# A change to a kernel

A Trainium2 kernel in raw Bass. Each change is traced through the code before it is run; then its result is given, and at the end why.

## The inputs

From the reference program:

~~~python
kernel_name = 'mk_prb_d1_jaxref_r4_4b6281'
~~~

The reference program's inputs, by name, type and shape:

~~~text
L0_attn_hidden_states: float32 [1, 2048, 512]
L0_attn_in_proj_w: float32 [2048, 512]
L0_attn_conv_w: float32 [1024, 4]
L0_attn_conv_b: float32 [1024]
L0_attn_x_proj_w: float32 [64, 1024]
L0_attn_dt_proj_w: float32 [1024, 32]
L0_attn_dt_proj_b: float32 [1024]
L0_attn_A: float32 [1024, 16]
L0_attn_D: float32 [1024]
L0_attn_out_proj_w: float32 [512, 1024]
L0_ffn_gate_w: float32 [64, 512]
L0_ffn_w_gate: float32 [64, 512, 352]
L0_ffn_w_up: float32 [64, 512, 352]
L0_ffn_w_down: float32 [64, 352, 512]
L0_ffn_sw_gate: float32 [512, 704]
L0_ffn_sw_up: float32 [512, 704]
L0_ffn_sw_down: float32 [704, 512]
~~~

## The kernel

This version passes the check below. Parts that the changes do not touch are left out, as marked.

~~~python
from contextlib import ExitStack
import concourse.bass as bass
from concourse import mybir
F32 = mybir.dt.float32
I32 = mybir.dt.int32
U32 = mybir.dt.uint32
ALU = mybir.AluOpType
ACT = mybir.ActivationFunctionType
AX = mybir.AxisListType.X
P = 128
T, H = 2048, 512
KH = H // P
CH = 512
NCH = T // CH
TJ = CH // P
DI, NS, RANK, TAPS = 1024, 16, 32, 4
ND = DI // P
STEPS = NCH * ND
E, TOPK, CAP, I = 64, 6, 64, 352
NP = E // 2
ISH = 704
NI = (ISH + P - 1) // P
ITAIL = ISH - (NI - 1) * P
IK = [(0, 128), (128, 128), (256, 96)]
XS = H + E
ROWS = T + CAP
GS = 2
NG = NS // GS
EPS = 1e-5
GATHER_AT, SCATTER_AT = 1, 4
assert NP == STEPS
def stage1(nc, io, keep):
    with ExitStack() as ctx:
        def sb(name, shape, dt=F32):
            return ctx.enter_context(nc.sbuf_tensor(name, shape, dt))
        def ps(name, shape):
            return ctx.enter_context(nc.psum_tensor(name, shape, F32))
        def sem(name):
            return ctx.enter_context(nc.semaphore(name))
# ... lines 40 to 70 left out
        V = sb("rank_T", [E, T])
# ... lines 72 to 78 left out
        xt = sb("conv_out", [P, ND, CH])
# ... lines 80 to 105 left out
        def _(sp):
            sp.dma_start(x[:, 0:TJ, :], io["x"][0:CH, :].rearrange("(j p) h -> p j h", p=P)).then_inc(s_x, 16)
            sp.dma_start(win[:, :, :], io["w_in_x"]).then_inc(s_w, 16)
            sp.dma_start(wgate[:, :, :], io["w_router"]).then_inc(s_w, 16)
            sp.dma_start(wxp[:, :, :], io["w_x_proj"]).then_inc(s_w, 16)
            sp.dma_start(cw[:, :, :], io["conv_w"]).then_inc(s_w, 16)
            sp.dma_start(cb[:, :], io["conv_b"]).then_inc(s_w, 16)
            sp.wait_ge(s_x, 16)
            sp.dma_start(x[:, TJ:, :], io["x"][CH:T, :].rearrange("(j p) h -> p j h", p=P)).then_inc(s_x, 16)
            sp.wait_ge(s_z, 1)
            sp.dma_start(io["xn_d"][T:ROWS, :], zero[0:CAP, :]).then_inc(s_zd, 16)
            sp.dma_start(io["xt_d"][STEPS], zero[:, 0:CH]).then_inc(s_zd, 16)
            sp.dma_start(io["ts_d"][NCH], zero[0:RANK, 0:CH]).then_inc(s_zd, 16)
            with sp.Fori(0, T // P) as n:
                sp.dma_start(io["moe_a"][bass.ds(n * P, P), :], zero[:, 0:H]).then_inc(s_zd, 16)
                sp.dma_start(io["moe_b"][bass.ds(n * P, P), :], zero[:, 0:H]).then_inc(s_zd, 16)
            with sp.Fori(0, NCH) as c:
                sp.wait_ge(s_sc, c + 1)
                sp.dma_start(xn_v[c], xs[:, :, :]).then_inc(s_xns, 16)
                sp.wait_ge(s_xt, ND * c + ND)
                sp.dma_start(io["xt_d"][0:STEPS].rearrange("(c d) p t -> c p d t", d=ND)[c], xt[:, :, :]).then_inc(s_xts, 16)
                sp.wait_ge(s_ssm, c + 1)
                sp.dma_start(io["ts_d"][c], ssm[0:RANK, bass.ds(c * CH, CH)]).then_inc(s_bcs, 16)
                sp.dma_start(io["bc_d"][:, bass.ds(c * CH, CH)], ssm[RANK:E, bass.ds(c * CH, CH)]).then_inc(s_bcs, 16)
            sp.wait_ge(s_zd, 16 * (3 + 2 * T // P))
            sp.wait_ge(s_xns, 16 * (NCH + 1))
            sp.wait_ge(s_xts, 16 * (NCH + 1))
            sp.wait_ge(s_bcs, 32 * NCH)
        @block.gpsimd
        def _(pool):
            pool.memset(zero[:, :], 0.0).then_inc(s_z, 1)
            pool.memset(ident[:, :], 0.0).then_inc(s_ident, 1)
            pool.memset(mhalf[:, :], -0.5).then_inc(s_const, 1)
            pool.wait_ge(s_ident, 1)
            pool.affine_select(out=ident[:, :], in_=ident[:, :], compare_op=ALU.not_equal, fill=1.0, base=0,
                               pattern=[[-1, P]], channel_multiplier=1).then_inc(s_ident, 1)
            pool.iota(eioi[:, :, :], [[0, TJ], [1, E]], base=0, channel_multiplier=0).then_inc(s_const, 1)
            pool.iota(tioi[:, :], [[-P, NCH * TJ]], base=T, channel_multiplier=-1).then_inc(s_const, 1)
            pool.iota(sioi[:, :], [[1, CAP]], base=0, channel_multiplier=0).then_inc(s_const, 1)
            pool.sem_inc(s_xns, 16)
            pool.sem_inc(s_xts, 16)
            pool.wait_ge(s_const, 1)
            with pool.Fori(0, NCH) as c:
                pool.wait_ge(s_var, c + 1)
                pool.tensor_tensor(rstd[:, :], vare[:, :], mhalf[:, :], ALU.pow).then_inc(s_rstd, 1)
        @block.vector
        def _(dve):
# ... lines 153 to 157 left out
            PRE, PER = 3, TJ + TJ + 1 + 1 + 1 + TJ + TJ + 1 + TOPK + 1 + ND * (TAPS - 2)
            with dve.Fori(0, NCH) as c:
                done = [0]
                def chain(ins):
                    done[0] += 1
                    return ins.then_inc(s_dve, 1)
                def settled(apart=False):
                    dve.wait_ge(s_dve, PER * c + (PRE + done[0]))
                    if apart:
                        dve.sem_inc(s_past, 1)
                settled()
                dve.wait_ge(s_x, 32)
                for j in range(TJ):
                    chain(dve.bn_stats(stats[:, j, :], x[:, bass.ds(c * TJ + j, 1), :].rearrange("p a h -> p (a h)")))
                settled(apart=True)
                for j in range(TJ):
# ... lines 174 to 178 left out
                for j in range(TJ):
                    dve.tensor_scalar(xs[:, j, 0:H], x[:, bass.ds(c * TJ + j, 1), :].rearrange("p a h -> p (a h)"),
                                      mv[:, j, 0:1], rstd[:, j:j + 1], ALU.subtract, ALU.mult).then_inc(s_xn, 1)
                def conv(d):
                    for k in range(TAPS - 1):
                        if k == 0:
                            dve.wait_ge(s_acc, ND * c + d + 1)
                        else:
                            settled()
                        ins = dve.scalar_tensor_tensor(acc[:, d % 2, :], xr[:, d, k:k + CH], cw[:, d, k:k + 1],
                                                       acc[:, d % 2, :], ALU.mult, ALU.add)
                        ins.then_inc(s_conv, 1) if k == TAPS - 2 else chain(ins)
                conv(0)
                conv(1)
# ... lines 193 to 203 left out
                dve.wait_ge(s_sc, c + 1)
                dve.sem_inc(s_past, 1)
                for j in range(TJ):
                    chain(dve.max(m8[:, j, :], xs[:, j, H:XS]))
# ... lines 208 to 220 left out
                dve.tensor_tensor(val[:, :, :], chosen[:, :, :],
                                  tio[:, bass.ds(c * TJ, TJ)].unsqueeze(2).to_broadcast([P, TJ, E]), ALU.mult).then_inc(s_val, 1)
                for d in range(3, ND):
                    conv(d)
# ... lines 225 to 240 left out
            dve.wait_ge(s_dve, base + n + 3)
            dve.tensor_copy(lid2[:, 0:CAP], lidx[0:NP, :]).then_inc(s_lid, 1)
            dve.tensor_copy(lid2[:, CAP:2 * CAP], lidx[NP:E, :]).then_inc(s_lid, 1)
            dve.wait_ge(s_lps2, 1)
            dve.tensor_copy(gidx[:, 0:NP], pL_gather).then_inc(s_idx, 1)
            dve.tensor_copy(gidx[:, NP:], pL_gather[:, 0:1]).then_inc(s_idx, 1)
            dve.tensor_copy(sidx[:, 1:], pL_scatter).then_inc(s_idx, 1)
            dve.tensor_copy(sidx[:, 0:1], pL_scatter[:, 0:1]).then_inc(s_idx, 1)
            dve.wait_ge(s_idx, 4)
        @block.scalar
        def _(act):
            act.wait_ge(s_w, 80)
            with act.Fori(0, NCH) as c:
                act.wait_ge(s_conv, ND * c + ND)
                act.activation(xr[:, :, 0:TAPS - 1], xr[:, :, CH:CH + TAPS - 1], ACT.Copy).then_inc(s_halo, 1)
                act.wait_ge(s_xT, c + 1)
                act.activation(xnT[:, :, bass.ds(c * CH, CH)], pT[:, :, :], ACT.Copy).then_inc(s_xnT, 1)
                act.wait_ge(s_lps, c + 1)
                act.activation(lT[:, :], pL[:, :], ACT.Copy).then_inc(s_lT, 1)
                act.wait_ge(s_halo, c + 1)
                act.wait_ge(s_xts, 16 * c + 16)
                def first_tap(d):
                    act.wait_ge(s_in, ND * c + d + 1)
                    act.activation(xr[:, d, TAPS - 1:], pIn[d % 2][:, :], ACT.Copy)
                    act.activation(acc[:, d % 2, :], pIn[d % 2][:, :], ACT.Identity, bias=cb[:, d:d + 1],
                                   scale=cw[:, d, TAPS - 1:TAPS]).then_inc(s_acc, 1)
                def silu(d):
                    act.wait_ge(s_conv, ND * c + (ND + d + 1))
                    act.activation(xt[:, d, :], acc[:, d % 2, :], ACT.Silu).then_inc(s_xt, 1)
                first_tap(0)
                first_tap(1)
                act.wait_ge(s_sh, c + 1)
                act.activation(ex[:, :, :], sh[:, :, :], ACT.Exp).then_inc(s_ex, 1)
                for d in range(2, ND):
                    silu(d - 2)
                    act.wait_ge(s_xt, ND * c + (d - 1))
                    first_tap(d)
                silu(ND - 2)
                silu(ND - 1)
                act.wait_ge(s_vps, c + 1)
                act.activation(V[:, bass.ds(c * CH, CH)], pV, ACT.Copy).then_inc(s_V, 1)
                act.wait_ge(s_sps, c + 1)
                act.activation(ssm[:, bass.ds(c * CH, CH)], pL[:, :], ACT.Copy).then_inc(s_ssm, 1)
        @block.tensor
        def _(pe):
            pe.wait_ge(s_ident, 2)
            pe.wait_ge(s_w, 80)
            with pe.Fori(0, NCH) as c:
                for j in range(TJ):
                    pe.wait_ge(s_xn, TJ * c + (j + 1))
                    for k in range(KH):
                        ins = pe.transpose(pT[:, k, j * P:(j + 1) * P], xs[:, j, k * P:(k + 1) * P], ident[:, :])
                ins.then_inc(s_xT, 1)
                pe.wait_ge(s_xnT, c + 1)
                pe.sem_inc(s_past, 1)
                for k in range(KH):
                    ins = pe.matmul(pL[:, :], wgate[:, k, :], xnT[:, k, bass.ds(c * CH, CH)], start=k == 0, stop=k == KH - 1)
                ins.then_inc(s_lps, 1)
                def in_proj(d):
                    if d >= 2:
                        pe.wait_ge(s_acc, ND * c + (d - 1))
                    for k in range(KH):
                        ins = pe.matmul(pIn[d % 2][:, :], win[:, k, d * P:(d + 1) * P], xnT[:, k, bass.ds(c * CH, CH)],
                                        start=k == 0, stop=k == KH - 1)
                    ins.then_inc(s_in, 1)
                in_proj(0)
                in_proj(1)
                pe.wait_ge(s_lT, c + 1)
                pe.sem_inc(s_past, 1)
                for j in range(TJ):
                    ins = pe.transpose(lg[:, j, :], lT[:, j * P:(j + 1) * P], ident[0:E, 0:E])
                ins.then_inc(s_lg, 1)
                for d in range(2, ND):
                    in_proj(d)
                pe.wait_ge(s_val, c + 1)
                pe.sem_inc(s_past, 1)
                for j in range(TJ):
                    ins = pe.transpose(pV[:, j * P:(j + 1) * P], val[:, j, :], ident[:, :])
                ins.then_inc(s_vps, 1)
                for d in range(ND):
                    pe.wait_ge(s_xt, ND * c + (d + 1))
                    pe.sem_inc(s_past, 1)
                    ins = pe.matmul(pL[:, :], wxp[:, d, :], xt[:, d, :], start=d == 0, stop=d == ND - 1)
                ins.then_inc(s_sps, 1)
                pe.wait_ge(s_V, c + 1)
                pe.wait_ge(s_ssm, c + 1)
            pe.wait_ge(s_lid, 2)
            pe.transpose(pL_gather, lid2[:, :], ident[0:NP, 0:NP])
            pe.transpose(pL_scatter, lidx[:, :], ident[0:E, 0:E]).then_inc(s_lps2, 1)
def stage2(nc, io, keep):
    with ExitStack() as ctx:
        def sb(name, shape, dt=F32):
            return ctx.enter_context(nc.sbuf_tensor(name, shape, dt))
        def ps(name, shape):
            return ctx.enter_context(nc.psum_tensor(name, shape, F32))
        def sem(name):
            return ctx.enter_context(nc.semaphore(name))
# ... lines 338 to 341 left out
        wu = sb("w_up_pair", [P, 2, KH, I])
        wd = sb("w_down_pair", [P, 2, len(IK), H])
        wz = sb("w_in_gate", [P, 2, KH, P])
        wdt = sb("w_dt", [RANK, 2, P])
        ts = sb("ts_tile", [RANK, 2, CH])
        xt = sb("xt_tile", [P, 2, CH])
        A = sb("A_par", [P, ND, NS])
        Dp = sb("D_par", [P, 2 * ND])
# ... lines 350 to 353 left out
        dbx = sb("dB_x", [P, 2, GS, CH])
        hc = sb("h_times_C", [P, 2, GS, CH])
        sz = sb("silu_gate", [P, CH])
        yd = sb("y_skip", [P, CH])
        gb = sb("y_gated", [P, 2, CH])
        carry = sb("state_carry", [P, ND + STEPS, NS])
        xg = sb("tokens_of_pair", [P, 2, XS])
        xgT = sb("tokens_T", [P, KH, P])
        sg = sb("silu_g", [P, I])
        hh = sb("expert_h", [P, I])
        hT = sb("expert_h_T", [P, len(IK), P])
        yo = sb("expert_y", [P, 2, H])
        wsc = sb("score_of_slot", [P, 2])
        gi = sb("gather_rows", [P, 2], I32)
        si = sb("scatter_rows", [CAP, 2, 2], I32)
        hps = ps("p_state", [P, 2, GS, CH])
        pY = ps("p_y", [P, CH])
        pG, pU = ps("p_g", [P, CH]), ps("p_u", [P, CH])
        pM = ps("p_misc", [P, CH])
        s_par = sem("params_loaded")
        s_tile = [sem(f"tile_loaded{u}") for u in range(2)]
        s_B = [sem(f"B_loaded{q}") for q in range(4)]
        s_C = [sem(f"C_loaded{q}") for q in range(4)]
        s_wg, s_wu, s_wd = sem("w_gate_loaded"), sem("w_up_loaded"), sem("w_down_loaded")
        s_xg = [sem(f"tokens_gathered{u}") for u in range(2)]
        s_yz = sem("zero_rows_set")
# ... lines 380 to 383 left out
        s_dbx, s_dA, s_scan, s_hc, s_sum, s_cry = (sem("dbx_ready"), sem("dA_ready"), sem("scan_done"), sem("hc_ready"),
                                                   sem("hc_summed"), sem("carry_saved"))
        s_xTps, s_xT, s_zps, s_sz, s_gps, s_ups, s_sg, s_hh, s_hTps, s_hT, s_yps, s_yo = (
            sem("tokensT_in_psum"), sem("tokensT_ready"), sem("gate_in_psum"), sem("silu_gate_ready"),
            sem("expert_g_in_psum"), sem("expert_u_in_psum"), sem("silu_g_ready"), sem("h_ready"), sem("hT_in_psum"), sem("hT_ready"),
            sem("expert_y_in_psum"), sem("expert_y_ready"))
        s_past = sem("wait_passed2")
        s_yd, s_g, s_gst, s_c0 = sem("y_skip_ready"), sem("gated_ready"), sem("gated_stored"), sem("carry_cleared")
        wg_v = io["w_gate"].rearrange("e (p k) i -> e p k i", k=KH)
        wu_v = io["w_up"].rearrange("e (p k) i -> e p k i", k=KH)
        block = ctx.enter_context(nc.Block())
        @block.sync
        def _(sp):
            sp.dma_start(A[:, :, :], io["A"]).then_inc(s_par, 16)
            sp.dma_start(Dp[:, :], io["D"]).then_inc(s_par, 16)
            sp.dma_start(dtb[:, :], io["dt_b"]).then_inc(s_par, 16)
            def load_tile(c, d):
                u = d % 2
                sp.dma_start(wdt[:, u, :], io["w_dt"][d]).then_inc(s_tile[u], 16)
                sp.dma_start(ts[:, u, :], io["ts_d"][c + d // ND]).then_inc(s_tile[u], 16)
                sp.dma_start(xt[:, u, :], io["xt_d"][ND * c + d]).then_inc(s_tile[u], 16)
                sp.dma_start(wz[:, u, :, :], io["w_in_g"][d]).then_inc(s_tile[u], 16)
            def load_bc(dst, first, c, q, s_q):
                rows = io["bc_d"][first + 4 * q:first + 4 * q + 4, bass.ds(c * CH, CH)]
                sp.dma_start(dst[:, 4 * q:4 * q + 4, :], rows.unsqueeze(0).to_broadcast([P, 4, CH])).then_inc(s_q[q], 16)
            load_tile(0, 0)
            sp.sem_inc(s_gst, 32)
            sp.sem_inc(s_wd, 64)
            with sp.Fori(0, NCH) as c:
                for d in range(ND):
                    i = ND * c + d
                    if d == 0:
                        for q in range(4):
                            sp.wait_ge(s_dbx, NG * ND * c + 2 * (q + 1))
                            load_bc(Bb, 0, c, q, s_B)
                            sp.wait_ge(s_hc, NG * ND * c + 2 * (q + 1))
                            load_bc(Cb, NS, c, q, s_C)
                    for w, w_v, s_used, s_loaded in ((wg, wg_v, s_gps, s_wg), (wu, wu_v, s_ups, s_wu)):
                        sp.wait_ge(s_used, i + 1)
                        for a in range(2):
                            sp.dma_start(w[:, a, :, :], w_v[i + NP * a]).then_inc(s_loaded, 16)
                    sp.wait_ge(s_g, i + 1)
                    sp.dma_start(io["g_d"][i], gb[:, 1 - d % 2, :]).then_inc(s_gst, 16)
                    load_tile(c, d + 1)
                    sp.wait_ge(s_yps, i + 1)
                    for a in range(2):
                        sp.dma_start(wd[:, a, 0:2, :], io["w_down"][i + NP * a][0:2 * P, :].rearrange("(m p) h -> p m h", p=P)).then_inc(s_wd, 16)
                        sp.dma_start(wd[0:I - 2 * P, a, 2, :], io["w_down"][i + NP * a][2 * P:I, :]).then_inc(s_wd, 16)
            sp.wait_ge(s_g, STEPS + 1)
            sp.dma_start(io["g_d"][STEPS], gb[:, 1, :]).then_inc(s_gst, 16)
            sp.wait_ge(s_gst, 16 * (STEPS + 3))
            sp.wait_ge(s_tile[0], 64 * (STEPS // 2 + 1))
        @block.gpsimd
        def _(pool):
            pool.sem_inc(s_dbx, NG)
            pool.memset(yo[:, :, :], 0.0).then_inc(s_yz, 1)
            pool.iota(si[:, :, :], [[0, 2], [0, 2]], base=T, channel_multiplier=1).then_inc(s_si, 1)
            pool.wait_ge(s_yz, 1)
            pool.dma_start(io["moe_a"][T:ROWS, :], yo[0:CAP, 0, :]).then_inc(s_sa, 16)
            pool.dma_start(io["moe_b"][T:ROWS, :], yo[0:CAP, 0, :]).then_inc(s_sb, 16)
            def gather(n, u):
                pool.tensor_copy(gi[:, u:u + 1], gidx[:, n:n + 1] if isinstance(n, int) else gidx[:, bass.ds(n, 1)]).then_inc(s_gi, 1)
                pool.wait_ge(s_gi, n + 1)
                pool.sem_inc(s_past, 1)
                pool.indirect_dma_start(xg[:, u, :], None, io["xn_d"],
                                        bass.IndirectOffsetOnAxis(ap=gi[:, u:u + 1].bitcast(U32), axis=0)).then_inc(s_xg[u], 16)
            def scatter(n, u, last=False):
                pool.wait_ge(s_yo, n + 1)
                pool.wait_ge(s_sa, 16 * n + 16)
                pool.wait_ge(s_sb, 16 * n + 16)
                if not last:
                    for a in range(2):
                        at = n + NP * a
                        col = sidx[:, at:at + 1] if isinstance(n, int) else sidx[:, bass.ds(at, 1)]
                        pool.tensor_copy(si[:, 1 - u, a:a + 1], col).then_inc(s_si, 1)
                pool.wait_ge(s_si, 2 * n + (1 if last else 3))
                pool.sem_inc(s_past, 1)
                for a, (acc, s_s) in enumerate(((io["moe_a"], s_sa), (io["moe_b"], s_sb))):
                    pool.indirect_dma_start(acc, bass.IndirectOffsetOnAxis(ap=si[:, u, a:a + 1].bitcast(U32), axis=0),
                                            yo[CAP * a:CAP * a + CAP, u, :], None, compute_op=ALU.add).then_inc(s_s, 16)
            gather(0, 0)
            with pool.Fori(0, NCH) as c:
                with pool.Fori(0, ND // 2) as j:
                    for u in range(2):
                        i = ND * c + (2 * j + u)
                        pool.wait_ge(s_dtx, i + 1)
                        for g in range(NG):
                            if g % 2 == 0:
                                pool.wait_ge(s_B[g // 2], 16 * c + 16)
                            pool.wait_ge(s_scan, NG * i + (g + 1))
                            pool.tensor_tensor(dbx[:, g % 2, :, :], dtx[:, u, :].unsqueeze(1).to_broadcast([P, GS, CH]),
                                               Bb[:, GS * g:GS * g + GS, :], ALU.mult).then_inc(s_dbx, 1)
                            if g == GATHER_AT:
                                pool.wait_ge(s_xT, i + 1)
                                gather(i + 1, 1 - u)
                            if g == SCATTER_AT:
                                scatter(i, u)
            scatter(STEPS, 0)
            scatter(STEPS + 1, 1, last=True)
            pool.wait_ge(s_sa, 16 * (STEPS + 3))
            pool.wait_ge(s_sb, 16 * (STEPS + 3))
        @block.vector
        def _(dve):
            dve.sem_inc(s_scan, 2)
            dve.sem_inc(s_hc, NG)
            dve.sem_inc(s_dt, 1)
            for t in (carry[:, :, :], hps[:, :, :, :], pY[:, :], pG[:, :], pU[:, :], wd[:, :, :, :], hT[:, :, :], wsc[:, :], xt[:, 1, :], sz[:, :]):
                dve.memset(t, 0.0).then_inc(s_c0, 1)
            dve.wait_ge(s_c0, 10)
            dve.wait_ge(s_par, 48)
            def next_dt(n, u, half):
                dve.wait_ge(s_zl, n + 1)
                dve.tensor_tensor(dt[:, u, :], zr[:, :], zl[:, :], ALU.add).then_inc(s_dt, 1)
                dve.wait_ge(s_dt, n + 2)
                dve.wait_ge(s_tile[u], 64 * half)
                dve.tensor_tensor(dtx[:, u, :], dt[:, u, :], xt[:, u, :], ALU.mult).then_inc(s_dtx, 1)
            def skip_and_gate(n, u, d):
                dve.wait_ge(s_sum, NG * n + 2)
                dve.scalar_tensor_tensor(yd[:, :], xt[:, u, :], Dp[:, d], pY[:, :], ALU.mult, ALU.add).then_inc(s_yd, 1)
                dve.wait_ge(s_yd, n + 1)
                dve.wait_ge(s_sz, n + 1)
                dve.wait_ge(s_gst, 16 * n + 16)
                dve.tensor_tensor(gb[:, u, :], yd[:, :], sz[:, :], ALU.mult).then_inc(s_g, 1)
            next_dt(0, 0, 1)
            with dve.Fori(0, NCH) as c:
                with dve.Fori(0, ND // 2) as j:
                    for u in range(2):
                        i = ND * c + (2 * j + u)
                        half = ND // 2 * c + (j + 1)
                        for g in range(NG):
                            dve.wait_ge(s_dA, NG * i + (g + 1))
                            dve.wait_ge(s_dbx, NG * i + (NG + g + 1))
                            for s in range(GS):
                                n = GS * g + s
                                ins = dve.tensor_tensor_scan(
                                    hps[:, g % 2, s, :], hps[:, g % 2, s, :], dbx[:, g % 2, s, :],
                                    carry[:, bass.ds(i, 1), n:n + 1].rearrange("p a b -> p (a b)"), ALU.mult, ALU.add)
                            ins.then_inc(s_scan, 1)
                            if g == 0:
                                skip_and_gate(i, 1 - u, bass.ds(2 * j + (u + ND - 1), 1))
                            dve.wait_ge(s_scan, NG * i + (g + 3))
                            dve.wait_ge(s_sum, NG * i + (g + 1))
                            if g % 2 == 0:
                                dve.wait_ge(s_C[g // 2], 16 * c + 16)
                            dve.tensor_tensor(hc[:, g % 2, :, :], hps[:, g % 2, :, :], Cb[:, GS * g:GS * g + GS, :],
                                              ALU.mult).then_inc(s_hc, 1)
                            if g == 5:
                                dve.wait_ge(s_sg, i + 1)
                                dve.wait_ge(s_ups, i + 2)
                                dve.tensor_tensor(hh[:, :], sg[:, :], pU[:, 0:I], ALU.mult).then_inc(s_hh, 1)
                            if g == 6:
                                next_dt(i + 1, 1 - u, half + u)
            skip_and_gate(STEPS, 1, bass.ds(2 * ND - 1, 1))
        @block.scalar
        def _(act):
            act.sem_inc(s_sz, 1)
            act.sem_inc(s_yo, 1)
            act.preload_act_table_set("natural_log_exp_and_others")
            act.wait_ge(s_par, 48)
            def softplus(n, d):
                act.wait_ge(s_dtps, n + 1)
                act.wait_ge(s_dt, n + 1)
                b = dtb[:, d:d + 1] if isinstance(d, int) else dtb[:, bass.ds(d, 1)]
                act.activation(zr[:, :], pM[:, :], ACT.Relu, bias=b)
                act.activation(za[:, :], pM[:, :], ACT.Abs, bias=b).then_inc(s_za, 1)
                act.wait_ge(s_za, n + 1)
                act.activation(zl[:, :], za[:, :], ACT.Exp, scale=-1.0).then_inc(s_ze, 1)
                act.wait_ge(s_ze, n + 1)
                act.activation(zl[:, :], zl[:, :], ACT.Ln, bias=1.0).then_inc(s_zl, 1)
            def weight_outputs(n, u):
                act.wait_ge(s_yps, n + 1)
                act.wait_ge(s_sa, 16 * n + 16)
                act.wait_ge(s_sb, 16 * n + 16)
                act.activation(yo[:, u, :], pG[:, :], ACT.Copy, scale=wsc[:, u:u + 1]).then_inc(s_yo, 1)
            def take_hT(n):
                act.wait_ge(s_hTps, n + 1)
                act.activation(hT[:, :, :].rearrange("p m s -> p (m s)"), pU[:, 0:len(IK) * P], ACT.Copy).then_inc(s_hT, 1)
            softplus(0, 0)
            act.wait_ge(s_c0, 10)
            with act.Fori(0, NCH) as c:
                with act.Fori(0, ND // 2) as j:
                    for u in range(2):
                        i = ND * c + (2 * j + u)
                        d = 2 * j + u
                        def save_carry(row, g):
                            act.activation(carry[:, bass.ds(row, 1), GS * g:GS * g + GS].rearrange("p a b -> p (a b)"),
                                           hps[:, g % 2, :, CH - 1], ACT.Copy).then_inc(s_cry, 1)
                        act.wait_ge(s_dt, i + 2)
                        for g in range(NG):
                            act.wait_ge(s_hc, NG * i + (NG + g - 1))
                            if g < 2:
                                save_carry(i + (ND - 1), g + NG - 2)
                            else:
                                save_carry(i + ND, g - 2)
                            act.wait_ge(s_cry, NG * i + (g + 1))
                            for s in range(GS):
                                ins = act.activation(hps[:, g % 2, s, :], dt[:, u, :], ACT.Exp,
                                                     scale=A[:, bass.ds(d, 1), GS * g + s:GS * g + s + 1].rearrange("p a b -> p (a b)"))
                            ins.then_inc(s_dA, 1)
                            if g == 0:
                                act.wait_ge(s_xTps, i + 1)
                                for a in range(2):
                                    r = slice(CAP * a, CAP * a + CAP)
                                    act.activation(wsc[r, u:u + 1], xg[r, u, bass.ds(i + (H + NP * a), 1)], ACT.Copy)
                                act.activation(xgT[:, :, :].rearrange("p k s -> p (k s)"), pM[:, :], ACT.Copy).then_inc(s_xT, 1)
                                take_hT(i)
                            if g == 4:
                                act.wait_ge(s_zps, i + 1)
                                act.wait_ge(s_g, i + 1)
                                act.activation(sz[:, :], pM[:, :], ACT.Silu).then_inc(s_sz, 1)
                                act.wait_ge(s_gps, i + 2)
                                act.activation(sg[:, :], pG[:, 0:I], ACT.Silu).then_inc(s_sg, 1)
                                act.preload_act_table_set("natural_log_exp_and_others")
                            if g == 6:
                                softplus(i + 1, d + 1)
                            if g == 7:
                                weight_outputs(i, 1 - u)
            take_hT(STEPS)
            weight_outputs(STEPS, 1)
        @block.tensor
        def _(pe):
            for s_free in (s_gps, s_ups, s_hTps):
                pe.sem_inc(s_free, 1)
            pe.sem_inc(s_sum, 2)
            def dt_proj(n, u, half):
                pe.wait_ge(s_tile[u], 64 * half)
                pe.matmul(pM[:, :], wdt[:, u, :], ts[:, u, :], start=True, stop=True).then_inc(s_dtps, 1)
            def tokens_T(n, u, half):
                pe.wait_ge(s_xg[u], 16 * half)
                pe.wait_ge(s_za, n + 1)
                xgk = xg[:, u, 0:H].rearrange("s (p k) -> s k p", k=KH)
                for k in range(KH):
                    ins = pe.transpose(pM[:, k * P:(k + 1) * P], xgk[:, k, :], ident[:, :])
                ins.then_inc(s_xTps, 1)
            def gate_or_up(n, pX, w, s_w, s_done):
                pe.wait_ge(s_w, 32 * n + 32)
                for k in range(KH):
                    for a in range(2):
                        r = slice(CAP * a, CAP * a + CAP)
                        ins = pe.matmul(pX[r, 0:I], xgT[:, k, r], w[:, a, k, :], start=k == 0, stop=k == KH - 1)
                ins.then_inc(s_done, 1)
            def down(n):
                pe.wait_ge(s_hT, n + 1)
                pe.wait_ge(s_wd, 64 * n + 64)
                for m, (at, k) in enumerate(IK):
                    for a in range(2):
                        r = slice(CAP * a, CAP * a + CAP)
                        ins = pe.matmul(pG[r, :], hT[0:k, m, r], wd[0:k, a, m, :], start=m == 0, stop=m == len(IK) - 1)
                ins.then_inc(s_yps, 1)
            dt_proj(0, 0, 1)
            tokens_T(0, 0, 1)
            pe.wait_ge(s_c0, 10)
            with pe.Fori(0, NCH) as c:
                with pe.Fori(0, ND // 2) as j:
                    for u in range(2):
                        i = ND * c + (2 * j + u)
                        half = ND // 2 * c + (j + 1)
                        def sum_states(g):
                            pe.wait_ge(s_hc, NG * i + (NG + g + 1))
                            if g == 0:
                                pe.wait_ge(s_yd, i + 1)
                            for s in range(GS):
                                ins = pe.matmul(pY[:, :], ident[:, :], hc[:, g % 2, s, :], start=g + s == 0, stop=g == NG - 1 and s == GS - 1)
                            ins.then_inc(s_sum, 1)
                        sum_states(0)
                        pe.wait_ge(s_xT, i + 1)
                        for k in range(KH):
                            ins = pe.matmul(pM[:, :], wz[:, u, k, :], xnT[:, k, bass.ds(c * CH, CH)], start=k == 0, stop=k == KH - 1)
                        ins.then_inc(s_zps, 1)
                        sum_states(1)
                        pe.wait_ge(s_yo, i + 1)
                        gate_or_up(i, pG, wg, s_wg, s_gps)
                        sum_states(2)
                        pe.wait_ge(s_hT, i + 1)
                        gate_or_up(i, pU, wu, s_wu, s_ups)
                        sum_states(3)
                        sum_states(4)
                        pe.wait_ge(s_sz, i + 2)
                        dt_proj(i + 1, 1 - u, half + u)
                        pe.wait_ge(s_sg, i + 1)
                        down(i)
                        sum_states(5)
                        sum_states(6)
                        pe.wait_ge(s_hh, i + 1)
                        for m, (at, n) in enumerate(IK):
                            ins = pe.transpose(pU[0:n, m * P:(m + 1) * P], hh[:, at:at + n], ident[:, :])
                        ins.then_inc(s_hTps, 1)
                        tokens_T(i + 1, 1 - u, half + u)
                        sum_states(7)
            down(STEPS)
def stage3(nc, io, keep):
    with ExitStack() as ctx:
        def sb(name, shape, dt=F32):
            return ctx.enter_context(nc.sbuf_tensor(name, shape, dt))
        def ps(name, shape):
            return ctx.enter_context(nc.psum_tensor(name, shape, F32))
        def sem(name):
            return ctx.enter_context(nc.semaphore(name))
        xnT = keep["xnT"]
        swg, swu = sb("sw_gate", [P, KH, ISH]), sb("sw_up", [P, KH, ISH])
        swd = sb("sw_down", [P, NI, H])
        wo = sb("w_out", [P, ND, H])
# ... lines 686 to 689 left out
        res = sb("out_tile", [P, 2, H])
        pG = [ps(f"p_shared_g{b}", [P, CH]) for b in range(2)]
        pU = [ps(f"p_shared_u{b}", [P, CH]) for b in range(2)]
        pO = [ps(f"p_out{b}", [P, H]) for b in range(2)]
        s_w, s_gc, s_xc = sem("weights3_loaded"), sem("gated_loaded"), sem("residuals_loaded")
        s_gu, s_sg, s_hs, s_o = sem("shared_gu_in_psum"), sem("shared_silu_ready"), sem("shared_h_ready"), sem("out_in_psum")
        s_past = sem("wait_passed3")
        s_p1, s_base, s_res, s_st = sem("residual_part"), sem("residual_ready"), sem("out_ready"), [sem(f"out_stored{b}") for b in range(2)]
# ... lines 698 to 700 left out
        out_v = io["out"].rearrange("(c j p) h -> c j p h", p=P, j=TJ)
        g_v = io["g_d"][1:STEPS + 1].rearrange("(c d) p t -> c p d t", d=ND)
        rows = [min(P, ISH - m * P) for m in range(NI)]
        block = ctx.enter_context(nc.Block())
        @block.sync
        def _(sp):
            sp.dma_start(swg[:, :, :], io["sw_gate"].rearrange("(k p) i -> p k i", p=P)).then_inc(s_w, 16)
            sp.dma_start(swu[:, :, :], io["sw_up"].rearrange("(k p) i -> p k i", p=P)).then_inc(s_w, 16)
            sp.dma_start(swd[:, 0:NI - 1, :], io["sw_down"][0:(NI - 1) * P, :].rearrange("(m p) h -> p m h", p=P)).then_inc(s_w, 16)
            sp.dma_start(swd[0:ITAIL, NI - 1, :], io["sw_down"][(NI - 1) * P:ISH, :]).then_inc(s_w, 16)
            sp.dma_start(wo[:, :, :], io["w_out"]).then_inc(s_w, 16)
            for b in range(2):
                sp.sem_inc(s_st[b], 16)
            with sp.Fori(0, NCH) as c:
                sp.wait_ge(s_o, TJ * c + 1)
                sp.dma_start(gc[:, :, :], g_v[c]).then_inc(s_gc, 16)
                sp.wait_ge(s_base, c + 1)
                sp.wait_ge(s_res, TJ * c + 1)
                sp.dma_start(xc[:, :, :], x_v[c]).then_inc(s_xc, 16)
                sp.dma_start(ma[:, :, :], ma_v[c]).then_inc(s_xc, 16)
                sp.dma_start(mb[:, :, :], mb_v[c]).then_inc(s_xc, 16)
                for j in range(TJ):
                    sp.wait_ge(s_res, TJ * c + (j + 2))
                    sp.dma_start(out_v[c][j], res[:, j % 2, :]).then_inc(s_st[j % 2], 16)
            for b in range(2):
                sp.wait_ge(s_st[b], 16 * (NCH * TJ // 2 + 1))
        @block.gpsimd
        def _(pool):
            pool.sem_inc(s_base, 1)
            with pool.Fori(0, NCH) as c:
                pool.wait_ge(s_xc, 48 * c + 48)
                pool.tensor_tensor(ma[:, :, :], ma[:, :, :], mb[:, :, :], ALU.add).then_inc(s_p1, 1)
                pool.wait_ge(s_p1, c + 1)
                pool.tensor_tensor(xc[:, :, :], xc[:, :, :], ma[:, :, :], ALU.add).then_inc(s_base, 1)
        @block.vector
        def _(dve):
            dve.sem_inc(s_res, 1)
            dve.sem_inc(s_hs, 2)
            with dve.Fori(0, NCH) as c:
                for m, n in enumerate(rows):
                    dve.wait_ge(s_sg, NI * c + (m + 1))
                    dve.tensor_tensor(hs[0:n, m, :], sg[0:n, m % 2, :], pU[m % 2][0:n, :], ALU.mult).then_inc(s_hs, 1)
                dve.wait_ge(s_base, c + 2)
                for j in range(TJ):
                    dve.wait_ge(s_o, TJ * c + (j + 2))
                    dve.wait_ge(s_st[j % 2], 8 * TJ * c + 16 * (j // 2 + 1))
                    dve.tensor_tensor(res[:, j % 2, :], xc[:, j, :], pO[j % 2][:, :], ALU.add).then_inc(s_res, 1)
        @block.scalar
        def _(act):
            with act.Fori(0, NCH) as c:
                for m, n in enumerate(rows):
                    act.wait_ge(s_gu, NI * c + (m + 1))
                    act.wait_ge(s_hs, NI * c + (m + 1))
                    act.activation(sg[0:n, m % 2, :], pG[m % 2][0:n, :], ACT.Silu).then_inc(s_sg, 1)
        @block.tensor
        def _(pe):
            pe.sem_inc(s_o, 1)
            pe.wait_ge(s_w, 80)
            with pe.Fori(0, NCH) as c:
                for m, n in enumerate(rows):
                    pe.wait_ge(s_hs, NI * c + (m + 1))
                    pe.sem_inc(s_past, 1)
                    for pX, w in ((pG, swg), (pU, swu)):
                        for k in range(KH):
                            ins = pe.matmul(pX[m % 2][0:n, :], w[:, k, m * P:m * P + n], xnT[:, k, bass.ds(c * CH, CH)],
                                            start=k == 0, stop=k == KH - 1)
                    ins.then_inc(s_gu, 1)
                pe.wait_ge(s_gc, 16 * c + 16)
                for j in range(TJ):
                    if j < 2:
                        pe.wait_ge(s_res, TJ * c + 1)
                    else:
                        pe.wait_ge(s_res, TJ * c + j)
                    t = slice(j * P, (j + 1) * P)
                    for d in range(ND):
                        pe.matmul(pO[j % 2][:, :], gc[:, d, t], wo[:, d, :], start=d == 0, stop=False)
                    if j == 0:
                        pe.wait_ge(s_hs, NI * c + (NI + 2))
                    for m, n in enumerate(rows):
                        ins = pe.matmul(pO[j % 2][:, :], hs[0:n, m, t], swd[0:n, m, :], start=False, stop=m == NI - 1)
                    ins.then_inc(s_o, 1)
def layer_kernel(nc, io):
    with ExitStack() as ctx:
        keep = {
            "xnT": ctx.enter_context(nc.sbuf_tensor("xn_T", [P, KH, T], F32)),
            "ident": ctx.enter_context(nc.sbuf_tensor("identity", [P, P], F32)),
            "gidx": ctx.enter_context(nc.sbuf_tensor("gather_lists", [P, NP + 1], I32)),
            "sidx": ctx.enter_context(nc.sbuf_tensor("scatter_lists", [CAP, E + 1], I32)),
        }
        with ExitStack() as first:
            keep["ssm"] = first.enter_context(nc.sbuf_tensor("x_proj_out", [E, T], F32))
# ... lines 792 to 794 left out
def kernel(**inputs):
    import numpy as np
    import concourse.bacc as bacc
    from concourse.bass_utils import run_bass_kernel_spmd
    v = {k.split("_", 2)[2]: np.asarray(a) for k, a in inputs.items()}
    tiled = lambda a: np.ascontiguousarray(a.reshape(-1, P, a.shape[-1]).transpose(1, 0, 2))
    wi = v["in_proj_w"]
    wz = np.stack([tiled(wi[DI + d * P:DI + (d + 1) * P].T) for d in range(ND)])
    wdt = np.ascontiguousarray(v["dt_proj_w"].T.reshape(RANK, ND, P).transpose(1, 0, 2))
    col = lambda a: np.ascontiguousarray(a.reshape(ND, P).T)
    dtb = col(v["dt_proj_b"])
    arrays = {
        "x": v["hidden_states"].reshape(T, H),
        "w_in_x": tiled(wi[:DI].T),
        "w_in_g": np.concatenate([wz, wz[:1]]),
        "conv_w": tiled(v["conv_w"]),
        "conv_b": col(v["conv_b"]),
        "w_x_proj": tiled(v["x_proj_w"].T),
        "w_dt": np.concatenate([wdt, wdt[:1]]),
        "dt_b": np.concatenate([dtb, dtb[:, :1]], axis=1),
        "A": tiled(v["A"]),
        "D": np.concatenate([col(v["D"])] * 2, axis=1),
        "w_out": tiled(v["out_proj_w"].T),
        "w_router": tiled(v["gate_w"].T),
        "w_gate": v["w_gate"], "w_up": v["w_up"], "w_down": v["w_down"],
        "sw_gate": v["sw_gate"], "sw_up": v["sw_up"], "sw_down": v["sw_down"],
    }
    arrays = {k: np.ascontiguousarray(a) for k, a in arrays.items()}
    nc = bacc.Bacc("TRN2", target_bir_lowering=False, num_devices=1)
    io = {k: nc.dram_tensor(f"in_{k}", a.shape, F32, kind="ExternalInput").ap() for k, a in arrays.items()}
    for name, shape in (("xn_d", (ROWS, XS)), ("moe_a", (ROWS, H)), ("moe_b", (ROWS, H)), ("xt_d", (STEPS + 1, P, CH)),
                        ("g_d", (STEPS + 1, P, CH)), ("bc_d", (2 * NS, T)), ("ts_d", (NCH + 1, RANK, CH))):
        io[name] = nc.dram_tensor(name, shape, F32, kind="Internal").ap()
    io["out"] = nc.dram_tensor("out", (T, H), F32, kind="ExternalOutput").ap()
    layer_kernel(nc, io)
    r = run_bass_kernel_spmd(nc, [{f"in_{k}": a for k, a in arrays.items()}], core_ids=[0])
    return r.results[0]["out"].reshape(1, T, H)
~~~

## The check

Each version is built for the chip and then run in the instruction-level simulator with its race detector on. The run must end, and the outputs must be finite and agree with the reference within bounds. A version can fail by a data race, a semaphore race, a deadlock, NaN or inf, wrong values, a read of memory that it has not written, or a refusal by the build. The simulator fills memory that was never written with NaN and refuses most reads of bytes that still belong to an earlier tile.

## Change 1, to the kernel above

~~~diff
--- before.py
+++ after.py
@@ -363,7 +363,7 @@
         hh = sb("expert_h", [P, I])
         hT = sb("expert_h_T", [P, len(IK), P])
         yo = sb("expert_y", [P, 2, H])
-        wsc = sb("score_of_slot", [P, 2])
+        wsc = sb("score_of_slot", [P, STEPS + 2])
         gi = sb("gather_rows", [P, 2], I32)
         si = sb("scatter_rows", [CAP, 2, 2], I32)
         hps = ps("p_state", [P, 2, GS, CH])
@@ -408,7 +408,6 @@
                 sp.dma_start(dst[:, 4 * q:4 * q + 4, :], rows.unsqueeze(0).to_broadcast([P, 4, CH])).then_inc(s_q[q], 16)
             load_tile(0, 0)
             sp.sem_inc(s_gst, 32)
-            sp.sem_inc(s_wd, 64)
             with sp.Fori(0, NCH) as c:
                 for d in range(ND):
                     i = ND * c + d
@@ -425,10 +424,6 @@
                     sp.wait_ge(s_g, i + 1)
                     sp.dma_start(io["g_d"][i], gb[:, 1 - d % 2, :]).then_inc(s_gst, 16)
                     load_tile(c, d + 1)
-                    sp.wait_ge(s_yps, i + 1)
-                    for a in range(2):
-                        sp.dma_start(wd[:, a, 0:2, :], io["w_down"][i + NP * a][0:2 * P, :].rearrange("(m p) h -> p m h", p=P)).then_inc(s_wd, 16)
-                        sp.dma_start(wd[0:I - 2 * P, a, 2, :], io["w_down"][i + NP * a][2 * P:I, :]).then_inc(s_wd, 16)
             sp.wait_ge(s_g, STEPS + 1)
             sp.dma_start(io["g_d"][STEPS], gb[:, 1, :]).then_inc(s_gst, 16)
             sp.wait_ge(s_gst, 16 * (STEPS + 3))
@@ -487,9 +482,9 @@
             dve.sem_inc(s_scan, 2)
             dve.sem_inc(s_hc, NG)
             dve.sem_inc(s_dt, 1)
-            for t in (carry[:, :, :], hps[:, :, :, :], pY[:, :], pG[:, :], pU[:, :], wd[:, :, :, :], hT[:, :, :], wsc[:, :], xt[:, 1, :], sz[:, :]):
+            for t in (carry[:, :, :], hps[:, :, :, :], pY[:, :], pG[:, :], pU[:, :], hT[:, :, :], wsc[:, :], xt[:, 1, :], sz[:, :]):
                 dve.memset(t, 0.0).then_inc(s_c0, 1)
-            dve.wait_ge(s_c0, 10)
+            dve.wait_ge(s_c0, 9)
             dve.wait_ge(s_par, 48)
             def next_dt(n, u, half):
                 dve.wait_ge(s_zl, n + 1)
@@ -519,14 +514,14 @@
                                     hps[:, g % 2, s, :], hps[:, g % 2, s, :], dbx[:, g % 2, s, :],
                                     carry[:, bass.ds(i, 1), n:n + 1].rearrange("p a b -> p (a b)"), ALU.mult, ALU.add)
                             ins.then_inc(s_scan, 1)
-                            if g == 0:
-                                skip_and_gate(i, 1 - u, bass.ds(2 * j + (u + ND - 1), 1))
                             dve.wait_ge(s_scan, NG * i + (g + 3))
                             dve.wait_ge(s_sum, NG * i + (g + 1))
                             if g % 2 == 0:
                                 dve.wait_ge(s_C[g // 2], 16 * c + 16)
                             dve.tensor_tensor(hc[:, g % 2, :, :], hps[:, g % 2, :, :], Cb[:, GS * g:GS * g + GS, :],
                                               ALU.mult).then_inc(s_hc, 1)
+                            if g == 0:
+                                skip_and_gate(i, 1 - u, bass.ds(2 * j + (u + ND - 1), 1))
                             if g == 5:
                                 dve.wait_ge(s_sg, i + 1)
                                 dve.wait_ge(s_ups, i + 2)
@@ -537,7 +532,6 @@
         @block.scalar
         def _(act):
             act.sem_inc(s_sz, 1)
-            act.sem_inc(s_yo, 1)
             act.preload_act_table_set("natural_log_exp_and_others")
             act.wait_ge(s_par, 48)
             def softplus(n, d):
@@ -551,15 +545,20 @@
                 act.wait_ge(s_ze, n + 1)
                 act.activation(zl[:, :], zl[:, :], ACT.Ln, bias=1.0).then_inc(s_zl, 1)
             def weight_outputs(n, u):
+                col = wsc[:, n:n + 1] if isinstance(n, int) else wsc[:, bass.ds(n, 1)]
                 act.wait_ge(s_yps, n + 1)
                 act.wait_ge(s_sa, 16 * n + 16)
                 act.wait_ge(s_sb, 16 * n + 16)
-                act.activation(yo[:, u, :], pG[:, :], ACT.Copy, scale=wsc[:, u:u + 1]).then_inc(s_yo, 1)
+                act.activation(yo[:, u, :], pG[:, :], ACT.Copy, scale=col).then_inc(s_yo, 1)
+            def load_wd(n):
+                for a in range(2):
+                    act.dma_start(wd[:, a, 0:2, :], io["w_down"][n + NP * a][0:2 * P, :].rearrange("(m p) h -> p m h", p=P)).then_inc(s_wd, 16)
+                    act.dma_start(wd[0:I - 2 * P, a, 2, :], io["w_down"][n + NP * a][2 * P:I, :]).then_inc(s_wd, 16)
             def take_hT(n):
                 act.wait_ge(s_hTps, n + 1)
                 act.activation(hT[:, :, :].rearrange("p m s -> p (m s)"), pU[:, 0:len(IK) * P], ACT.Copy).then_inc(s_hT, 1)
             softplus(0, 0)
-            act.wait_ge(s_c0, 10)
+            act.wait_ge(s_c0, 9)
             with act.Fori(0, NCH) as c:
                 with act.Fori(0, ND // 2) as j:
                     for u in range(2):
@@ -580,12 +579,14 @@
                                 ins = act.activation(hps[:, g % 2, s, :], dt[:, u, :], ACT.Exp,
                                                      scale=A[:, bass.ds(d, 1), GS * g + s:GS * g + s + 1].rearrange("p a b -> p (a b)"))
                             ins.then_inc(s_dA, 1)
-                            if g == 0:
+                            if g == 1:
                                 act.wait_ge(s_xTps, i + 1)
                                 for a in range(2):
                                     r = slice(CAP * a, CAP * a + CAP)
-                                    act.activation(wsc[r, u:u + 1], xg[r, u, bass.ds(i + (H + NP * a), 1)], ACT.Copy)
+                                    act.activation(wsc[r, bass.ds(i + 2, 1)], xg[r, u, bass.ds(i + (H + NP * a), 1)], ACT.Copy)
                                 act.activation(xgT[:, :, :].rearrange("p k s -> p (k s)"), pM[:, :], ACT.Copy).then_inc(s_xT, 1)
+                                weight_outputs(i, u)
+                                load_wd(i)
                                 take_hT(i)
                             if g == 4:
                                 act.wait_ge(s_zps, i + 1)
@@ -596,13 +597,13 @@
                                 act.preload_act_table_set("natural_log_exp_and_others")
                             if g == 6:
                                 softplus(i + 1, d + 1)
-                            if g == 7:
-                                weight_outputs(i, 1 - u)
+            weight_outputs(STEPS, 0)
+            load_wd(STEPS)
             take_hT(STEPS)
-            weight_outputs(STEPS, 1)
+            weight_outputs(STEPS + 1, 1)
         @block.tensor
         def _(pe):
-            for s_free in (s_gps, s_ups, s_hTps):
+            for s_free in (s_gps, s_ups, s_hTps, s_yps):
                 pe.sem_inc(s_free, 1)
             pe.sem_inc(s_sum, 2)
             def dt_proj(n, u, half):
@@ -632,7 +633,7 @@
                 ins.then_inc(s_yps, 1)
             dt_proj(0, 0, 1)
             tokens_T(0, 0, 1)
-            pe.wait_ge(s_c0, 10)
+            pe.wait_ge(s_c0, 9)
             with pe.Fori(0, NCH) as c:
                 with pe.Fori(0, ND // 2) as j:
                     for u in range(2):
@@ -660,8 +661,6 @@
                         sum_states(4)
                         pe.wait_ge(s_sz, i + 2)
                         dt_proj(i + 1, 1 - u, half + u)
-                        pe.wait_ge(s_sg, i + 1)
-                        down(i)
                         sum_states(5)
                         sum_states(6)
                         pe.wait_ge(s_hh, i + 1)
@@ -670,6 +669,9 @@
                         ins.then_inc(s_hTps, 1)
                         tokens_T(i + 1, 1 - u, half + u)
                         sum_states(7)
+                        pe.wait_ge(s_sg, i + 1)
+                        down(i)
+            pe.wait_ge(s_yo, STEPS + 1)
             down(STEPS)
 def stage3(nc, io, keep):
     with ExitStack() as ctx:
@@ -816,7 +818,7 @@
         "D": np.concatenate([col(v["D"])] * 2, axis=1),
         "w_out": tiled(v["out_proj_w"].T),
         "w_router": tiled(v["gate_w"].T),
-        "w_gate": v["w_gate"], "w_up": v["w_up"], "w_down": v["w_down"],
+        "w_gate": v["w_gate"], "w_up": v["w_up"], "w_down": np.concatenate([v["w_down"][:1], v["w_down"]]),
         "sw_gate": v["sw_gate"], "sw_up": v["sw_up"], "sw_down": v["sw_down"],
     }
     arrays = {k: np.ascontiguousarray(a) for k, a in arrays.items()}
~~~

### Trace

1. The diff, in order.
- `wsc` grows from [P, 2] to [P, 34], one column per weighting (`STEPS + 2`).
- SP loses `sem_inc(s_wd, 64)`, the `s_yps` wait and the four `wd` DMAs per step.
- DVE no longer memsets `wd`, and the `s_c0` waits become 9 on DVE, ACT and PE.
- DVE does `hc` of g = 0 before `skip_and_gate`.
- ACT loses `sem_inc(s_yo, 1)`. `weight_outputs` takes column n and moves from g == 7 to g == 1 with parity u. `load_wd` is issued from ACT. The score, `xgT` and `take_hT` block moves from g == 0 to g == 1. The tail becomes 32, load 32, hT 32, 33.
- PE pre-increments `s_yps`, moves `down(i)` behind `sum_states(7)`, and waits `s_yo` >= 33 before `down(STEPS)`.
- The host puts expert 0 in front of `w_down`, giving 65 rows.

2. `s_c0`. The list now holds carry, hps, pY, pG, pU, hT, wsc, xt[:,1] and sz: nine memsets, nine increments. All three waits say 9, so none hangs and none passes early.

3. Which expert is in which buffer? `take_hT(i)` waits `s_hTps` >= i+1. PE gives 1 up front and one per step, so hT(i) is expert i-1, and hT(0) is the zeroed pU. `load_wd(i)` reads rows i and i+32 of the shifted array. For i = 1 these are experts 0 and 32; for i = 32 they are rows 32 and 64, experts 31 and 63. Row 64 is the last of 65. For i = 0 it reads experts 0 and 31, finite and multiplied by zero hT. `down(i)` is therefore expert i-1 throughout.

4. Weighting. `s_yps` starts at 1 and `down(n)` brings it to n+2. `weight_outputs(n)` waits n+1, so it sees `down(n-1)`, expert n-2. Its column n was written at step n-2 by `wsc[r, bass.ds(i + 2, 1)]` from that step's tokens. Column 2 is written at step 0 and read at step 2; columns 32 and 33 at steps 30 and 31, read in the tail. Columns 0 and 1 come from the memset. At n = 0 the product is zero pG by zero; at n = 1 it is the zero `down(0)` by zero. Width 34 covers index 33.

5. Scatter. `scatter(n)` waits `s_yo` >= n+1, now met by `weight_outputs(n)` into `yo[:, n % 2]`. Previously the seed stood for n = 0 and `weight_outputs(n-1)` served n. The first real expert still goes out with scatter(2), as `down(1)` feeds weighting 2, so the index lists keep their phase. Scatters 0 to 33 plus the initial store give 16*35, the pool's final wait.

6. Is `yo` overwritten while a scatter reads it? `weight_outputs(n)` waits `s_sa` and `s_sb` >= 16n+16, the initial store plus scatters 0 to n-1, so scatter n-2 on that half has finished. For n = 0 both initial stores from `yo[0:CAP, 0, :]` have landed, and these followed the memset through `s_yz`.

7. `wd` hazards. `load_wd(i)` stands behind the wait `s_yps` >= i+1 on ACT, so `down(i-1)` has read the old weights. Could the DMA pass ahead if that wait were attached to the activation? Two further waits, `s_sa` and `s_sb`, stand between `s_yps` and the activation, so the `s_yps` wait is met before the sequencer reaches them; the DMA itself needs nothing from the other two. Whether the builder would fold all three into one instruction is not shown. `down(i)` waits 64i+64, exactly i+1 loads of four DMAs. Load i+1 cannot be issued before `down(i)` finished, which followed the full count, so no later load can fill it. The last is 64*33, with `load_wd(STEPS)` present.

8. Without the memset, are unwritten `wd` bytes read? The load writes rows 0:128 of m = 0, 1 and rows 0:96 of m = 2. `down` reads `wd[0:k, ...]` with k = 128, 128, 96. All are written. The Trainium skill's DMA page makes DMAs from ACT hardware-generated like SP's, so the issuing engine is legal; there is no cast and no transpose.

9. pG. `down(i-1)` ends PE's step i-1, ACT reads it in `weight_outputs(i)` and gives `s_yo` = i+1, and `gate_or_up(i, pG)` waits for i+1. ACT's Silu reads it after `s_gps` >= i+2; `down(i)` waits `s_sg` >= i+1. In the tail no gate separates weighting 32 from `down(32)`: the added `s_yo` >= 33 does, as weightings 0 to 32 make 33. Two engines never share the bank at once. The two a-groups are in different quadrants.

10. hT and pU. `take_hT(i)` overwrites hT after ACT waited on `down(i-1)`. PE writes pU in `gate_or_up(i, pU)` only after `s_hT` >= i+1. In the tail `take_hT(32)` follows weighting 32, hence `down(31)`.

11. xg, xgT, pM. The two score copies precede the `xgT` copy on ACT, whose queue is strict FIFO by the Trainium skill's TensorE page; `s_xT` comes from the last of them. The pool's gather(i+1, 1-u) waits for it at g == 1, and PE writes pM for z only after it. A score column is read two steps later, behind the chain s_xT, PE, `s_yps`; that closes the same-engine read-after-write.

12. Does moving `hc(i,0)` ahead of `skip_and_gate` hurt? It waits `s_scan` >= 8i+3 (its own scan, seed 2) and `s_sum` >= 8i+1, which is sum(i-1, 6), the last reader of `hc[:, 0]`. PE's `sum_states(0)` waits for both `s_hc` and `s_yd` >= i+1, so pY is not restarted before yd has read it. The Cb load needs only `s_dbx` and `s_hc` counts of earlier steps and SP's progress through step i-1.

13. Deadlock at step 0: ACT g == 1 needs tokens_T(0), issued before the loop, `s_yps` 1, stores 16 and `s_hTps` 1. All are available. The pool's g == 1 waits for `s_xT`, and ACT has already issued dA for g = 1, so DVE proceeds. Middle, i = 9: ACT g == 1 needs `down(8)`, which needs sum 7 of step 8, `s_sg` 9, `s_hT` 9 and `s_wd` 576, all from step 8. Sum 7 needs hc(8,7), which does not need ACT's step 9. DVE's skip(9) needs sum(8,7), ahead of `down(8)` on PE. `s_sa` 160 is scatter(8), in pool step 8, needing weighting 8. ACT g == 4 needs gate(9), behind sum 1 and `s_yo` 10, both supplied from ACT g <= 1. Tail: weighting 32 needs down(31); down(32) needs `s_yo` 33, load 32 and hT 32; weighting 33 needs `s_yps` 34. No cycle.

14. The lost `s_yps` wait on SP. Did other loads lean on it? `load_tile` is guarded by `s_g` >= i+1, which follows sum(i-1,7) and so PE's reads of `wz[:, 1-u]`. The wg and wu loads use `s_gps` and `s_ups`. The `g_d` stores' semaphore has no completion carried by `s_yps`, so its relations are untouched.

15. Space: `wsc` grows by 128 bytes per partition; the total cannot be formed, as declarations are omitted. The Copy with scale from a [P,1] SBUF column is legal on ACT.

16. Weighing: every moved count matches its producer, and the one-step shift is balanced by the prepended expert and the i+2 column. The riskiest new access is ACT's `wd` DMA against `down(i-1)`, closed by `act.wait_ge(s_yps, n + 1)`; next is `down(STEPS)` on pG, closed by `pe.wait_ge(s_yo, STEPS + 1)`. The forecast is a pass, with residual doubt over how the builder places the waits before the ACT DMA.

Verdict before the run: it passes the check (chance of passing: 88 in 100).

### Result

The version passed the check.

## Why change 1 passed

A near version failed with a data race:

~~~text
RaceCondition: Single-core race (core 0)
WRITE(expert_h_T) without proper synchronization with prior op READ(expert_h_T) which is PE instruction #324, but this WRITE is only synchronized with PE instructions through #321.
Prior Instruction I-2684 :  PE Matmult wait:S[w_down_loaded]>=R[PE_tmp_2681] out=[dt.float32@p_g_set:[[512, 64], [1, 512]]] in=[dt.float32@w_down_pair_set:[[3072, 128], [1, 512]], dt.float32@expert_h_T_set:[[384, 128], [1, 64]]] start_tensor_calc=True stop_tensor_calc=False tile_size=(128, 64) tile_position=(0, 0) 
[cut]
~~~

From that version to this one (the hunks that bear on the fault; 6 others are left out):

~~~diff
--- before.py
+++ after.py
@@ -587,6 +586,7 @@
                                     act.activation(wsc[r, bass.ds(i + 2, 1)], xg[r, u, bass.ds(i + (H + NP * a), 1)], ACT.Copy)
                                 act.activation(xgT[:, :, :].rearrange("p k s -> p (k s)"), pM[:, :], ACT.Copy).then_inc(s_xT, 1)
+                                weight_outputs(i, u)
+                                load_wd(i)
                                 take_hT(i)
-                                weight_outputs(i, u)
                             if g == 4:
                                 act.wait_ge(s_zps, i + 1)
@@ -598,6 +598,7 @@
                             if g == 6:
                                 softplus(i + 1, d + 1)
+            weight_outputs(STEPS, 0)
+            load_wd(STEPS)
             take_hT(STEPS)
-            weight_outputs(STEPS, 0)
             weight_outputs(STEPS + 1, 1)
         @block.tensor
~~~

The change puts `down(i)` behind `sum_states(7)`, after the increment of `s_hTps`. The `s_hTps` wait in `take_hT` therefore no longer shows that PE has finished reading `hT` for the previous `down`. Before the change, `down(i)` preceded the `hh` transposes that raise `s_hTps`, so that one wait covered both.

The passing version calls `weight_outputs(i, u)` before `take_hT(i)`. Its `act.wait_ge(s_yps, n + 1)` needs the last matmul of `down(i-1)`, since the seed is 1. The ACT copy into `hT` comes later in the same queue. The tail keeps the same order, so `down(31)` has finished before `take_hT(STEPS)`.

The near version called `take_hT(i)` first, in the loop and in the tail. Its message names a WRITE of `expert_h_T` against PE's READ, "only synchronized with PE instructions through #321", while the reader is #324. The prior instruction is a matmul into `p_g` from `w_down_pair` and `expert_h_T`, the first of a group in `down`. The write is likely the ACT copy in `take_hT`. #321 is likely the last transpose of `tokens_T`, which raises `s_xTps`: ACT waits for that count at the top of the same block, and only the two matmuls of `sum_states(7)` stand between it and #324. The transpose that carries `s_hTps` comes earlier still.

The rule comes from the code and the message: a wait covers only what PE finished up to that increment. Of the printed lines, the `load_wd` calls only issue the `wd` loads and add no wait for this pair; the other hunks are not printed.

The trace in hindsight. The forecast was right. Step 10 decided it: `take_hT(i)` overwrites `hT` after ACT has waited on `down(i-1)`, in the loop and in the tail. It did not say that `s_hTps` alone had stopped being enough, which is what the near run shows. Step 7 left open how the builder places the waits before the ACT DMA; the pass shows no race there in the simulator and settles nothing about the chip. Step 15 could form no space total because declarations are left out; the build accepted the kernel.

To carry over. When a matmul group moves behind the increment that a later overwrite of its operand waits for, check that the overwriting engine also waits on that group's own completion first, in the loop and in the tail.
